# A change to a kernel

A Trainium2 kernel in raw Bass. Each change is traced through the code before it is run; then its result is given, and at the end why.

## The inputs

From the reference program:

~~~python
kernel_name = 'mk_decoder_preln_d2_seqx_r8_73dbb5'
~~~

The reference program's inputs, by name, type and shape:

~~~text
x: float32 [16, 56, 256]
ctx_2048: float32 [16, 1500, 256]
mask_BxSx4224_bf0: bool [16, 56, 528]
L0_attn_W_qkv: float32 [8192, 256]
L0_attn_W_z: float32 [4096, 256]
L0_attn_W_b: float32 [32, 256]
L0_attn_W_a: float32 [32, 256]
L0_attn_conv_w: float32 [8192, 4]
L0_attn_dt_bias: float32 [32]
L0_attn_A_log: float32 [32]
L0_attn_norm_w: float32 [128]
L0_attn_W_out: float32 [256, 4096]
L0_xattn_wq: float32 [256, 256]
L0_xattn_wk: float32 [256, 256]
L0_xattn_wv: float32 [256, 256]
L0_xattn_wo: float32 [256, 256]
L0_ffn_gate_w: float32 [8, 256]
L0_ffn_w1: float32 [8, 512, 256]
L0_ffn_w2: float32 [8, 256, 512]
L0_ffn_w3: float32 [8, 512, 256]
L1_attn_Wq: float32 [256, 256]
L1_attn_bq: float32 [256]
L1_attn_Wk: float32 [128, 256]
L1_attn_bk: float32 [128]
L1_attn_Wv: float32 [128, 256]
L1_attn_bv: float32 [128]
L1_attn_Wo: float32 [256, 256]
L1_attn_bo: float32 [256]
L1_attn_rand_matrix: float32 [8, 16]
L1_xattn_Wq: float32 [256, 2048]
L1_xattn_Wk: float32 [256, 512]
L1_xattn_Wv: float32 [256, 512]
L1_xattn_Wo: float32 [2048, 256]
L1_xattn_q_norm_w: float32 [128]
L1_xattn_k_norm_w: float32 [128]
L1_ffn_W_r: float32 [8, 256]
L1_ffn_b_r: float32 [8]
L1_ffn_W1: float32 [1024, 256]
L1_ffn_b1: float32 [1024]
L1_ffn_W2: float32 [256, 1024]
L1_ffn_b2: float32 [256]
L1_ffn_A1: float32 [8, 8, 256]
L1_ffn_B1: float32 [8, 1024, 8]
L1_ffn_A2: float32 [8, 8, 1024]
L1_ffn_B2: float32 [8, 256, 8]
~~~

## The kernel

This version passes the check below. Parts that the changes do not touch are left out, as marked.

~~~python
from collections import namedtuple
from contextlib import ExitStack
import numpy as np
import concourse.bass as bass
from concourse import mybir
F32 = mybir.dt.float32
F32R = mybir.dt.float32r
ALU = mybir.AluOpType
ACT = mybir.ActivationFunctionType
AX = mybir.AxisListType
BATCH, SEQ, HID = 16, 56, 256
PAIRS = BATCH // 2
PT = 2 * SEQ
TOK = BATCH * SEQ
HALF = TOK // 2
# ... lines 16 to 18 left out
SPLIT_TERMS = ((0, 0), (0, 1), (1, 0))
# ... lines 20 to 41 left out
def sb(nc, ctx, name, shape, dt=F32):
    return ctx.enter_context(nc.sbuf_tensor(f"{name}_sb", list(shape), dt))
# ... lines 44 to 49 left out
def sems(nc, ctx, tag, names, pairs=""):
    ctx.callback(nc.all_engine_barrier)
    found = [sem(nc, ctx, f"{tag}_{n}") for n in names.split()]
    found += [[sem(nc, ctx, f"{tag}_{n}{j}") for j in range(2)] for n in pairs.split()]
    return namedtuple("Semaphores", f"{names} {pairs}")(*found)
def load_constants(nc, k, t):
    with ExitStack() as ctx:
        s = sems(nc, ctx, "init", "loaded filled")
# ... lines 58 to 64 left out
        def _(pool):
            nc.gpsimd.memset(k.ones[:], 1.0).then_inc(s.filled, 1)
            nc.gpsimd.memset(k.minus_half[:], -0.5).then_inc(s.filled, 1)
            nc.gpsimd.memset(k.half[:], 0.5).then_inc(s.filled, 1)
            nc.gpsimd.memset(k.eps6[:], 1e-6).then_inc(s.filled, 1)
            pool.wait_ge(s.filled, 4)
def store_result(nc, k, out):
    with ExitStack() as ctx:
        s = sems(nc, ctx, "end", "stored")
# ... lines 74 to 78 left out
def layernorm(nc, k, tag, loads, early=()):
    with ExitStack() as ctx:
# ... lines 81 to 86 left out
        s = sems(nc, ctx, tag, "loaded stats meanvar var_ready rstd_ready xn_ready turned copied")
# ... lines 88 to 96 left out
        def _(dve):
# ... lines 98 to 105 left out
            for p in range(PAIRS):
                nc.vector.tensor_scalar(xn[:, p, :], k.x[:, p, :], meanvar[:, p, 0:1], rstd[:, p:p + 1],
                                        ALU.subtract, ALU.mult).then_inc(s.xn_ready, 1)
            for b in (1, 3):
                dve.wait_ge(s.turned, b + 1)
                nc.vector.tensor_copy(k.xnT[:, b % CC, (b // CC) * HALF:(b // CC + 1) * HALF],
                                      ps[:, b, 0:HALF]).then_inc(s.copied, 1)
# ... lines 113 to 118 left out
        def _(pe):
            for b in range(4):
# ... lines 121 to 125 left out
                last.then_inc(s.turned, 1)
        @block.scalar
        def _(act):
            for b in (0, 2):
                act.wait_ge(s.turned, b + 1)
                nc.scalar.copy(k.xnT[:, b % CC, (b // CC) * HALF:(b // CC + 1) * HALF],
                               ps[:, b, 0:HALF]).then_inc(s.copied, 1)
def overlap_view(tensor, base, count, width):
    first = tensor[:, base, 0:width]
    return bass.AP(tensor=first.tensor, offset=first.offset, ap=[list(first.ap[0]), [1, count], [1, width]])
def gdn_gates(nc, k, t):
    with ExitStack() as ctx:
# ... lines 138 to 151 left out
        s = sems(nc, ctx, "gg", "product expb onep a_ready absa expa lna rate dt_ready done")
# ... lines 153 to 162 left out
        def _(act):
# ... lines 164 to 169 left out
            nc.scalar.activation(ln_a[:], exp_a[:], ACT.Ln, bias=1.0).then_inc(s.lna, 1)
        @block.vector
        def _(dve):
            dve.wait_ge(s.expb, 1)
            nc.vector.tensor_tensor(a[:], psv[:, :, NV:2 * NV],
                                    rows[:, 0:NV].unsqueeze(1).broadcast_to([PT, PAIRS, NV]), ALU.add)\
# ... lines 176 to 184 left out
            nc.vector.scalar_tensor_tensor(out=dt[:], in0=a[:], scalar=0.0, in1=ln_a[:],
                                           op0=ALU.max, op1=ALU.add).then_inc(s.dt_ready, 1)
# ... lines 187 to 192 left out
def gdn_project(nc, k, t, grp, s, ctx):
# ... lines 194 to 216 left out
    def _(pe):
        def project(h, n, q):
# ... lines 219 to 221 left out
            for c in range(CC):
                last = nc.tensor.matmul(proj[:, q % 4, 0:HALF], wt[h % 2][:, q // 2, c, :],
                                        k.xnT[:, c, (q % 2) * HALF:(q % 2 + 1) * HALF],
# ... lines 225 to 268 left out
    def _(act):
        for h in range(GK):
# ... lines 271 to 273 left out
            for q in range(8):
                tile, half = q // 2, q % 2
# ... lines 276 to 280 left out
                src = proj[:, q % 4, 0:HALF]
                nc.scalar.copy(raw[:, tile, half * PAIRS:(half + 1) * PAIRS, KC - 1:],
                               src.rearrange("c (b t) -> c b t", t=SEQ))
                nc.scalar.mul(conv[:, h % 2, tile, half * HALF:(half + 1) * HALF], src,
                              wc[h % 2][:, tile, KC - 1:KC]).then_inc(s.evac, 1)
    @block.vector
    def _(dve):
        def convolve(h, n, tile):
            dve.wait_ge(s.evac, 8 * n + 2 * tile + 2)
            dst = conv[:, h % 2, tile, :].rearrange("c (b t) -> c b t", t=SEQ)
            for tap in range(KC - 1):
# ... lines 292 to 294 left out
                nc.vector.scalar_tensor_tensor(out=dst, in0=raw[:, tile, :, tap:tap + SEQ],
                                               scalar=wc[h % 2][:, tile, tap:tap + 1], in1=dst,
                                               op0=ALU.mult, op1=ALU.add).then_inc(done, 1)
# ... lines 298 to 312 left out
        def values(h, n, tiles):
# ... lines 314 to 322 left out
        for new, old, n in heads():
            for part in range(4):
                if old is not None:
# ... lines 326 to 329 left out
                    else:
                        values(old, n - 1, (2 * part - 4, 2 * part - 3))
# ... lines 332 to 334 left out
    def _(pool):
        for new, old, n in heads():
            if old is not None:
                pool.wait_ge(s.nsq_ready, n)
                pool.wait_ge(s.v_done, 4 * (n - 1))
                nc.gpsimd.tensor_tensor(nk[:], nsq[:, 0, :], k.half[0:PT, 0:PAIRS], ALU.pow).then_inc(s.roots, 1)
# ... lines 341 to 398 left out
def gdn_solve(nc, k, t, grp, s, ctx):
# ... lines 400 to 428 left out
    def _(sp):
        for half in range(2):
            for b in range(2):
                r0 = half * SEQ + b * BLK
                sp.dma_start(k.scratch_a[half, b].rearrange("m r c -> r m c"),
                             k.apt[r0:r0 + BLK, 0, :, r0:r0 + BLK]).then_inc(s.a_out, 16)
        sp.wait_ge(s.a_out, 64 * (grp + 1))
        for half in range(2):
            sp.dma_start(flat(asys[half * SYS:(half + 1) * SYS]),
                         k.scratch_a[half].rearrange("b m r c -> m b (r c)")).then_inc(s.a_in, 16)
# ... lines 439 to 441 left out
        for half in range(2):
            sp.dma_start(k.scratch_t[half].rearrange("b m r c -> m b (r c)"),
                         flat(tsys[half * SYS:(half + 1) * SYS])).then_inc(s.t_out, 16)
        sp.wait_ge(s.t_out, 32 * (grp + 1))
        sp.wait_ge(s.zeroed, grp + 1)
        for half in range(2):
            for b in range(2):
                r0 = half * SEQ + b * BLK
                sp.dma_start(k.tt[r0:r0 + BLK, :, r0:r0 + BLK],
                             k.scratch_t[half, b].rearrange("m r c -> r m c")).then_inc(s.t_in, 16)
    @block.gpsimd
    def _(pool):
# ... lines 454 to 457 left out
        nc.gpsimd.memset(k.gmtt[:], 0.0).then_inc(s.zeroed, 1)
# ... lines 459 to 466 left out
    def _(dve):
        dve.wait_ge(s.a_in, 32 * (grp + 1))
        dve.wait_ge(s.t_zero, 2 * grp + 2)
        for c in range(1, BLK):
# ... lines 471 to 476 left out
            nc.vector.tensor_reduce(tsys[:, :, 0:c, c], prod[:, :, 0:c, 0:c], AX.X, ALU.add)\
                .then_inc(s.solved, 1)
def gdn_output(nc, k, t, grp, s, ctx):
# ... lines 480 to 504 left out
    def _(pe):
        pe.wait_ge(s.wo_in, 16 * grp + 16)
        for i in range(UNITS + 6):
# ... lines 508 to 547 left out
            if 0 <= u < UNITS:
# ... lines 549 to 553 left out
                last.then_inc(s.turned, 1)
            u = i - 6
            if 0 <= u < UNITS:
                p, q, m = unit(u)
                pe.wait_ge(s.ogT, upto(u))
                if q == 0:
                    pe.wait_ge(s.added, grp * PAIRS + p)
# ... lines 561 to 566 left out
    def _(act):
        for i in range(UNITS + 6):
# ... lines 569 to 580 left out
            if 0 <= u < UNITS:
                act.wait_ge(s.turned, upto(u))
# ... lines 583 to 586 left out
    def _(dve):
# ... lines 588 to 593 left out
        for i in range(UNITS + 6):
            u = i
            if u < UNITS:
# ... lines 597 to 600 left out
                nc.vector.tensor_tensor(quad(d[:, u % 2, :]), k.v[:, q * 4:q * 4 + 4, p, :], quad(ps[0:PT, Y[u % 2], :]),
                                        ALU.subtract).then_inc(s.d_ready, 1)
            u = i - 1
            if 0 <= u < UNITS:
# ... lines 605 to 607 left out
                nc.vector.tensor_tensor(r[:], ps[0:PT, R[u % 2], :], d[:, u % 2, :], ALU.add).then_inc(s.r_ready, 1)
            u = i - 2
            if 0 <= u < UNITS:
                dve.wait_ge(s.w, upto(u))
                dve.wait_ge(s.o, upto(u - 1))
                nc.vector.tensor_tensor(w[:], ps[0:PT, W, :], y[:, u % 3, :], ALU.add).then_inc(s.w_ready, 1)
            u = i - 3
            if 0 <= u < UNITS:
                dve.wait_ge(s.osq, upto(u))
                dve.wait_ge(s.mean, upto(u - 1))
                nc.vector.tensor_reduce(ssq[:], quad(osq[:]), AX.X, ALU.add).then_inc(s.ssq_o, 1)
# ... lines 619 to 621 left out
            if 0 <= u < UNITS and u % 2:
                p = u // 2
                dve.wait_ge(s.out, upto(u))
                nc.vector.tensor_tensor(k.x[:, p, :], k.x[:, p, :], ps[0:PT, OUT, 0:HID], ALU.add)\
                    .then_inc(s.added, 1)
    @block.gpsimd
    def _(pool):
        pool.wait_ge(s.rq, 2 * grp + 2)
        for i in range(UNITS + 6):
            u = i - 3
            if 0 <= u < UNITS:
# ... lines 633 to 636 left out
                nc.gpsimd.tensor_tensor(eps[:], mean[:], k.eps6[0:PT, 0:4], ALU.add).then_inc(s.eps, 1)
# ... lines 638 to 643 left out
                pool.wait_ge(s.turned, upto(u - 1))
                nc.gpsimd.tensor_tensor(quad(ogn[:]), quad(og[:]), fac[:].unsqueeze(2).broadcast_to([PT, 4, 128]),
                                        ALU.mult).then_inc(s.ogn, 1)
def gated_delta_rule(nc, k, t):
    with ExitStack() as ctx:
        k.beta = sb(nc, ctx, "beta", [PT, PAIRS, NV])
        k.logdecay = sb(nc, ctx, "logdecay", [PT, PAIRS, NV])
        k.after = sb(nc, ctx, "after", [PT, PT])
# ... lines 652 to 655 left out
        k.v = sb(nc, ctx, "values", [PT, GV, PAIRS, 128])
# ... lines 657 to 663 left out
        s = sems(nc, ctx, "gdn", "evac projected squared v_done ssq gm_done kq_done conv_done nsq_ready "
                 "conv_step padded roots rnk2 lead a_out a_in solved t_out t_in t_zero zeroed prod "
                 "wz_in wo_in silu z y_ready d_ready y r r_ready w w_ready o og osq ogn ogT turned out added "
                 "gate ssq_o mean eps root fac rq", pairs="w_in v_turned emm u_ready dec_ready apt")
        with nc.Fori(0, GROUPS) as grp:
# ... lines 669 to 671 left out
            with ExitStack() as both:
                k.gate = sb(nc, both, "gates", [PT, UNITS, 512])
                k.wo = sb(nc, both, "gdn_wo", [128, GV, HID])
# ... lines 675 to 682 left out
def context_projections(nc, k, t):
    with ExitStack() as ctx:
# ... lines 685 to 690 left out
        s = sems(nc, ctx, "cp", "product even odd padded")
# ... lines 692 to 697 left out
        def _(pe):
            for n in range(16):
                if n >= 8:
                    pe.wait_ge((s.even, s.odd)[n % 2], (n - 8) // 2 + 1)
                if n < 8:
                    w, f, half = (wq, wk)[n // 4], n // 2 % 2, n % 2
                    for c in range(CC):
                        last = nc.tensor.matmul(ps[:, n, 0:HALF], w[:, c, f * 128:(f + 1) * 128],
                                                k.xnT[:, c, half * HALF:(half + 1) * HALF],
# ... lines 707 to 715 left out
        def evacuate(eng, n, copy, scaled):
            eng.wait_ge(s.product, n + 1)
            done = (s.even, s.odd)[n % 2]
            if n < 4:
                f, half = n // 2, n % 2
                scaled(k.qP[:, f, half * PAIRS:(half + 1) * PAIRS, 0:SEQ],
                       ps[:, n, 0:HALF].rearrange("d (b n) -> d b n", n=SEQ), 1 / 16).then_inc(done, 1)
            elif n < 8:
                copy(k.knT[:, n // 2 % 2, n % 2 * HALF:(n % 2 + 1) * HALF], ps[:, n, 0:HALF]).then_inc(done, 1)
# ... lines 725 to 735 left out
def context_softmax(nc, k, t):
# ... lines 737 to 741 left out
    with ExitStack() as ctx:
# ... lines 743 to 753 left out
        s = sems(nc, ctx, "cs", "scored negmax exped turned act_copied dve_copied rtotal pv o_ready o_turned oT_ready "
                 "projected added")
# ... lines 756 to 769 left out
        def _(pe):
# ... lines 771 to 788 left out
            def turn_probs(p, rounds):
                for r in rounds:
# ... lines 791 to 797 left out
                    last.then_inc(s.turned, 1)
            def values(p):
# ... lines 800 to 810 left out
            def turn_output(p):
                pe.wait_ge(s.o_ready, p + 1)
                pe.wait_ge(s.added, p)
# ... lines 814 to 822 left out
            for i in range(PAIRS + 2):
# ... lines 824 to 836 left out
                if old is not None:
                    values(old)
        def copy_probs(eng, copy, p, r, copied):
            tiles = range(r * QT, min(r * QT + QT, NT))
            n = KT if tiles[0] < NKT else SEQ
            eng.wait_ge(s.turned, 4 * p + r + 1)
            copy(pT[0:n, tiles[0]:tiles[-1] + 1, :].rearrange("q i n -> q (i n)"),
                 ps_t[0:n, r % 2, 0:len(tiles) * 128]).then_inc(copied, 1)
        @block.scalar
        def _(act):
            for i in range(PAIRS + 1):
# ... lines 848 to 851 left out
                if new is not None:
# ... lines 853 to 855 left out
                    nc.scalar.activation(prob[:].rearrange("q (i n) -> q i n", i=4), ps_s[:, :, 0:SPAN], ACT.Exp,
                                         bias=negmax[:, new % 2:new % 2 + 1],
                                         accum_out=total[:, new % 2:new % 2 + 1]).then_inc(s.exped, 1)
        @block.vector
        def _(dve):
            for i in range(PAIRS + 2):
# ... lines 862 to 871 left out
                if older is not None:
                    dve.wait_ge(s.projected, older + 1)
                    nc.vector.tensor_tensor(k.x[:, older, :], k.x[:, older, :], ps_x[0:PT, 0, HID:2 * HID], ALU.add)\
                        .then_inc(s.added, 1)
# ... lines 876 to 886 left out
def add_projection(nc, k, tag, w, srcT, chunks, bias=None):
    with ExitStack() as ctx:
        ps = pb(nc, ctx, f"{tag}_ps", 8)
        s = sems(nc, ctx, tag, "product biased added")
# ... lines 891 to 899 left out
        def _(dve):
            if bias is not None:
                nc.vector.tensor_tensor(k.x[:], k.x[:], bias.unsqueeze(1).broadcast_to([PT, PAIRS, HID]),
                                        ALU.add).then_inc(s.biased, 1)
                dve.wait_ge(s.biased, 1)
            for p in range(PAIRS):
                dve.wait_ge(s.product, p + 1)
                nc.vector.tensor_tensor(k.x[:, p, :], k.x[:, p, :], ps[0:PT, p, 0:HID], ALU.add)\
                    .then_inc(s.added, 1)
def context_attention(nc, k, t):
    with ExitStack() as ctx:
# ... lines 911 to 916 left out
        k.ca = sems(nc, ctx, "ca", "", pairs="t_in n_in")
        context_projections(nc, k, t)
        context_softmax(nc, k, t)
def route(nc, k, tag, norm_tag, weight, bias, experts=8, loads=(), awaited=None,
          pool_work=None, act_work=None):
    N = PAIRS * experts
    with ExitStack() as ctx:
        w = sb(nc, ctx, f"{tag}_w", [128, CC, experts])
        earlier = sb(nc, ctx, f"{tag}_earlier", [PT, experts * experts])
        brow = sb(nc, ctx, f"{tag}_brow", [PT, experts]) if bias is not None else None
# ... lines 927 to 932 left out
        more = sb(nc, ctx, f"{tag}_more", [PT, N, experts])
        same = sb(nc, ctx, f"{tag}_same", [PT, N, experts])
        tie = sb(nc, ctx, f"{tag}_tie", [PT, N, experts])
        before = sb(nc, ctx, f"{tag}_before", [PT, N, experts])
        operands = [(w[:], weight), (earlier[:], k.t["earlier"])]
        if bias is not None:
            operands.append((brow[:], bias))
        layernorm(nc, k, norm_tag, operands)
        ps = pb(nc, ctx, f"{tag}_ps", 1)
        s = sems(nc, ctx, tag, "product ex chain")
# ... lines 943 to 969 left out
        def _(dve):
# ... lines 971 to 977 left out
            raw = ps[0:PT, 0, 0:N].rearrange("q (p e) -> q p e", p=PAIRS)
            if bias is None:
                step(nc.vector.tensor_copy(logit[:], raw))
            else:
                step(nc.vector.tensor_tensor(logit[:], raw, brow[:].unsqueeze(1)
                                             .broadcast_to([PT, PAIRS, experts]), ALU.add))
# ... lines 984 to 986 left out
            step(nc.vector.tensor_tensor(shifted[:], logit[:], top[:].unsqueeze(2)
                                         .broadcast_to([PT, PAIRS, experts]), ALU.subtract))
            dve.wait_ge(s.ex, 1)
            step(nc.vector.tensor_reduce(total[:], ex[:], AX.X, ALU.add))
# ... lines 991 to 1003 left out
            step(nc.vector.tensor_tensor(before[:], more[:], tie[:], ALU.add))
            wait_all()
            step(nc.vector.tensor_reduce(k.rank[:].rearrange("q p e -> q (p e)"), before[:], AX.X, ALU.add))
def expert_weights(nc, k):
    with ExitStack() as ctx:
# ... lines 1009 to 1011 left out
        s = sems(nc, ctx, "ew", "picked total rtotal done")
        block = ctx.enter_context(nc.Block())
        @block.vector
        def _(dve):
# ... lines 1016 to 1018 left out
            nc.vector.tensor_reduce(total[:], picked[:], AX.X, ALU.add).then_inc(s.total, 1)
# ... lines 1020 to 1024 left out
def swiglu_split(nc, k, s, pool, e, j, step):
    SPLITS = 4
    cols = (slice(0, 2 * CC * F0), slice(2 * CC * F0, None))[step // 2]
    if step == 0:
        pool.wait_ge(s.raw_in, 16 * e + 16)
    high, low = k.ws[:, j, 0, cols], k.ws[:, j, 1, cols]
    if step % 2 == 0:
        nc.gpsimd.tensor_tensor(high, k.raw[:, cols], k.ones[:, 0:1].broadcast_to([128, high.shape[1]]),
                                ALU.mult).then_inc(s.split, 1)
    else:
        pool.wait_ge(s.split, SPLITS * e + step)
        nc.gpsimd.tensor_tensor(low, k.raw[:, cols], high, ALU.subtract).then_inc(s.split, 1)
def swiglu_experts(nc, k, t, s):
    FT = F0 // 128
    W13 = CC * F0
    with ExitStack() as ctx:
        gate = sb(nc, ctx, "sw_gate", [128, 2, HALF])
        hid = sb(nc, ctx, "sw_hid", [128, 2, HALF])
        hs = sb(nc, ctx, "sw_hs", [128, 2, 2, FT, TOK], F32R)
        up = pb(nc, ctx, "sw_up", 4)
# ... lines 1045 to 1048 left out
        w2 = [[k.ws[:, j, a, 2 * W13:].rearrange("c (k n) -> c k n", k=FT) for a in range(2)] for j in range(2)]
        Q = 2 * FT
        SPLITS = 4
        def tile(x, q):
            return x[:, q % FT, (q // FT) * HALF:(q // FT + 1) * HALF]
# ... lines 1054 to 1059 left out
        def _(pe):
            with pe.Fori(0, E0 // 2) as i:
                for j in range(2):
                    e = i * 2 + j
                    pe.wait_ge(s.split, SPLITS * e + 2)
                    for q in range(Q):
                        f, half = q % FT, q // FT
                        pe.wait_ge(s.hidden, Q * e + max(q - 1, 0))
                        for m in range(2):
                            terms = [(c, a, b) for c in range(CC) for a, b in SPLIT_TERMS]
                            for c, a, b in terms:
                                last = nc.tensor.matmul(up[:, (q % 2) * 2 + m, 0:HALF],
                                                        w13[j][a][m][:, c, f * 128:(f + 1) * 128],
                                                        k.xs[:, b, c, half * HALF:(half + 1) * HALF],
                                                        start=((c, a, b) == terms[0]), stop=((c, a, b) == terms[-1]))
                        last.then_inc(s.upped, 1)
                    pe.wait_ge(s.split, SPLITS * e + 4)
                    for p in range(PAIRS):
                        if p % HPAIRS == 0:
                            pe.wait_ge(s.high, Q * e + (p // HPAIRS + 1) * FT)
                            pe.wait_ge(s.low, Q * e + (p // HPAIRS + 1) * FT)
                        pe.wait_ge(s.added, PAIRS * e + max(p - 3, 0))
                        terms = [(f, a, b) for f in range(FT) for a, b in SPLIT_TERMS]
                        for f, a, b in terms:
                            last = nc.tensor.matmul(down[0:PT, p % 4, 0:HID], hs[:, j, a, f, p * PT:(p + 1) * PT],
                                                    w2[j][b][:, f, :], start=((f, a, b) == terms[0]),
                                                    stop=((f, a, b) == terms[-1]))
                        last.then_inc(s.used[j], 1)
        @block.scalar
        def _(act):
            with act.Fori(0, E0 // 2) as i:
                for j in range(2):
                    e = i * 2 + j
                    for q in range(Q + 1):
                        if q < Q:
                            act.wait_ge(s.upped, Q * e + q + 1)
                            act.wait_ge(s.hidden, Q * e + max(q - 1, 0))
                            nc.scalar.activation(gate[:, q % 2, :], up[:, (q % 2) * 2, 0:HALF], ACT.Silu)\
# ... lines 1098 to 1104 left out
        def _(dve):
            with dve.Fori(0, E0 // 2) as i:
                for j in range(2):
                    e = i * 2 + j
                    for q in range(Q + 1):
                        if q < Q:
# ... lines 1111 to 1113 left out
                            nc.vector.tensor_tensor(hid[:, q % 2, :], gate[:, q % 2, :],
                                                    up[:, (q % 2) * 2 + 1, 0:HALF], ALU.mult).then_inc(s.hidden, 1)
                        if q:
                            dve.wait_ge(s.high, Q * e + q)
                            nc.vector.tensor_tensor(tile(hs[:, j, 1], q - 1), hid[:, (q - 1) % 2, :],
                                                    tile(hs[:, j, 0], q - 1), ALU.subtract).then_inc(s.low, 1)
                    for p in range(PAIRS):
                        dve.wait_ge(s.used[j], PAIRS * i + p + 1)
                        nc.vector.scalar_tensor_tensor(out=k.x[:, p, :], in0=down[0:PT, p % 4, 0:HID],
                                                       scalar=k.wfull[:, p, bass.ds(e, 1)], in1=k.x[:, p, :],
                                                       op0=ALU.mult, op1=ALU.add).then_inc(s.added, 1)
# ... lines 1125 to 1136 left out
def routed_swiglu(nc, k, t):
    with ExitStack() as ctx:
# ... lines 1139 to 1146 left out
        s = sems(nc, ctx, "sw", "raw_in split first_high x_split upped gated hidden high low added", pairs="used")
# ... lines 1148 to 1155 left out
        def low_parts(pool):
            for n, (high, low, src) in enumerate(first):
                pool.wait_ge(s.first_high, n + 1)
                done, by = (s.x_split, 1) if n == 0 else (s.split, 2)
                nc.gpsimd.tensor_tensor(low, src, high, ALU.subtract).then_inc(done, by)
# ... lines 1161 to 1165 left out
def feature_products(nc, k, t):
# ... lines 1167 to 1171 left out
    with ExitStack() as ctx:
# ... lines 1173 to 1193 left out
        s = sems(nc, ctx, "fp", "loaded product biased chain ssqm norm rnorm turned copied feat argued ready sined")
# ... lines 1195 to 1202 left out
        def _(pe):
# ... lines 1204 to 1210 left out
            for turn in range(PAIRS + 1):
                if turn < PAIRS:
                    if turn >= 2:
                        pe.wait_ge(s.copied, turn - 1)
# ... lines 1215 to 1218 left out
                    last.then_inc(s.turned, 1)
# ... lines 1220 to 1222 left out
                pe.wait_ge(s.copied, p + 1)
# ... lines 1224 to 1230 left out
        def _(act):
            act.wait_ge(s.ssqm, 1)
            nc.scalar.activation(norm[:], ssqm[:], ACT.Sqrt).then_inc(s.norm, 1)
            for p in range(PAIRS):
                act.wait_ge(s.turned, p + 1)
                if p >= 2:
                    act.wait_ge(s.feat, p - 1)
                nc.scalar.copy(rotT[:, p % 2, :], ps[:, p % 2, 0:3 * PT]).then_inc(s.copied, 1)
# ... lines 1239 to 1241 left out
        def _(dve):
# ... lines 1243 to 1248 left out
            for p in range(PAIRS):
                dve.wait_ge(s.product, p + 1)
                nc.vector.tensor_tensor(by_pair(qk, p), ps[0:PT, p, 0:QKH * AD], brow[:, 0:QKH * AD], ALU.add)\
                    .then_inc(s.biased, 1)
                nc.vector.tensor_tensor(k.vals[:, p, :], ps[0:PT, p, QKH * AD:], brow[:, QKH * AD:], ALU.add)\
# ... lines 1254 to 1260 left out
            step(nc.vector.tensor_tensor(rot[:], turned_by[:], crossed[:], ALU.add))
            step(nc.vector.tensor_tensor(sq[:], rot[:], rot[:], ALU.mult))
            step(nc.vector.tensor_reduce(ssq[:], sq[:], AX.X, ALU.add))
# ... lines 1264 to 1276 left out
            step(nc.vector.tensor_scalar(near[:], arg[:], float(1 / (2 * np.pi)), MAGIC, ALU.mult, ALU.add))
            step(nc.vector.tensor_scalar(sq[:], near[:], -MAGIC, None, ALU.add))
            step(nc.vector.scalar_tensor_tensor(out=rot[:], in0=sq[:], scalar=-TWO_PI_HI, in1=arg[:],
                                                op0=ALU.mult, op1=ALU.add))
            step(nc.vector.scalar_tensor_tensor(out=crossed[:], in0=sq[:], scalar=-TWO_PI_LO, in1=rot[:],
                                                op0=ALU.mult, op1=ALU.add))
            nc.vector.tensor_scalar(near[:], crossed[:], PI, -PI, ALU.min, ALU.max).then_inc(s.ready, 1)
def feature_mix(nc, k, t):
    QN, KN = AH * AD, AHKV * AD
    with ExitStack() as ctx:
# ... lines 1287 to 1292 left out
        s = sems(nc, ctx, "fm", "prod scored prod2 mixed out back turned copied")
# ... lines 1294 to 1305 left out
        def _(dve):
            for p in range(PAIRS):
                dve.wait_ge(s.prod, p + 1)
                nc.vector.tensor_reduce(score[:, p % 2], prod[:, p % 2], AX.X, ALU.add).then_inc(s.scored, 1)
# ... lines 1310 to 1315 left out
                nc.vector.tensor_reduce(mixed[:, p], prod2[:], AX.X, ALU.add).then_inc(s.mixed, 1)
# ... lines 1317 to 1327 left out
        def _(pe):
            pe.wait_ge(s.back, 16)
            for b in range(4):
# ... lines 1331 to 1334 left out
                last.then_inc(s.turned, 1)
        @block.scalar
        def _(act):
            for b in range(4):
                act.wait_ge(s.turned, b + 1)
                nc.scalar.mul(k.oT[:, b % CC, (b // CC) * HALF:(b // CC + 1) * HALF], ps[:, b, 0:HALF],
                              2.0 / AD).then_inc(s.copied, 1)
def feature_attention(nc, k, t):
    with ExitStack() as ctx:
# ... lines 1344 to 1351 left out
        add_projection(nc, k, "fa_out", k.wo, k.oT, CC, bias=k.bo[:])
def split_piece(nc, k, pool, pre, n, slot):
# ... lines 1354 to 1357 left out
    nc.gpsimd.tensor_tensor(k.piece[:, slot, 1], k.raw[:], k.piece[:, slot, 0], ALU.subtract)\
        .then_inc(pre.split, 1)
def grouped_queries(nc, k, t, pre):
    QUADS = PAIRS * XKV
    with ExitStack() as ctx:
# ... lines 1363 to 1375 left out
        s = sems(nc, ctx, "gq", "product squared ssq mean rms normed turned weight copied")
# ... lines 1377 to 1380 left out
        def _(sp):
# ... lines 1382 to 1385 left out
            for p in range(PAIRS):
                sp.wait_ge(s.copied, XKV * (p + 1))
# ... lines 1388 to 1391 left out
        def _(pe):
            for u in range(QUADS + 2):
# ... lines 1394 to 1402 left out
                if v >= 0:
                    pe.wait_ge(s.normed, v + 1)
                    if v >= 2:
                        pe.wait_ge(s.copied, v - 1)
# ... lines 1407 to 1409 left out
                    last.then_inc(s.turned, 1)
        @block.scalar
        def _(act):
            act.wait_ge(s.weight, 1)
            for u in range(QUADS + 2):
# ... lines 1415 to 1423 left out
                if v >= 0:
                    p, g = v // XKV, v % XKV
                    act.wait_ge(s.turned, v + 1)
                    if p >= 2:
                        act.wait_ge(out[p % 2], 16 * (p // 2))
                    nc.scalar.mul(qT[:, p % 2, :, g * 4:(g + 1) * 4, :].rearrange("d j h n -> d h j n"),
                                  pt[:, v % 2, 0:4 * PT].rearrange("d (h j n) -> d h j n", h=4, j=2), nws[:]).then_inc(s.copied, 1)
# ... lines 1431 to 1442 left out
        def _(dve):
            nc.vector.scalar_tensor_tensor(out=nws[:], in0=nw[:, 0:1], scalar=float(XD) ** -0.5, in1=nw[:, 1:2],
                                           op0=ALU.mult, op1=ALU.mult).then_inc(s.weight, 1)
            for u in range(QUADS):
                if u == QUADS // 2:
                    dve.wait_ge(pre.w_high, 1)
                    nc.vector.tensor_tensor(k.wkv[:, 1], wraw[:], k.wkv[:, 0], ALU.subtract).then_inc(pre.w_split, 1)
# ... lines 1450 to 1452 left out
                nc.vector.tensor_reduce(ssq[:, u % 2, :], quad(sq[:]), AX.X, ALU.add).then_inc(s.ssq, 1)
# ... lines 1454 to 1456 left out
                nc.vector.tensor_scalar(mean[:, u % 2, :], ssq[:, u % 2, :], 1.0 / XD, 1e-6, ALU.mult, ALU.add)\
                    .then_inc(s.mean, 1)
                dve.wait_ge(s.rms, u + 1)
                if u >= 2:
                    dve.wait_ge(s.turned, u - 1)
# ... lines 1462 to 1464 left out
def grouped_softmax(nc, k, t, pre):
# ... lines 1466 to 1471 left out
    with ExitStack() as ctx:
# ... lines 1473 to 1493 left out
        s = sems(nc, ctx, "gx", "scored negmax exped rtotal probn pv stored projected added "
                 "k_ps v_ps k_sq k_ssq k_mean k_rms k_normed v_copied wo_in", pairs="q_in")
        turned = [sem(nc, ctx, f"gx_turned{j}") for j in range(2)]
        copied = [sem(nc, ctx, f"gx_copied{j}") for j in range(2)]
# ... lines 1498 to 1501 left out
        def plan(first, last):
# ... lines 1503 to 1507 left out
            def values(e):
                tasks.append(("values", e, 0, (n - 1) % 2, ((n + 1) // 2, n // 2)))
# ... lines 1510 to 1515 left out
            for e in range(2 * HP):
# ... lines 1517 to 1538 left out
                if e or not first:
                    values(e - 1)
# ... lines 1541 to 1552 left out
        def ending():
            tasks = [("turn_probs", -1, r, r % 2, r // 2) for r in range(ROUNDS)]
            return tasks + [("values", -1, 0, (ROUNDS - 1) % 2, ((ROUNDS + 1) // 2, ROUNDS // 2)), ("project", -1, 0, None, None)]
# ... lines 1556 to 1599 left out
        def _(pe):
# ... lines 1601 to 1608 left out
            def product(psum, slot, tile, w0):
                lo = tile % QT * KT
                terms = [(c, a, b) for c in range(CC) for a, b in SPLIT_TERMS]
                for c, a, b in terms:
                    last = nc.tensor.matmul(psum[0:KT, 0, :], piece[:, slot, a, c, lo:lo + KT],
                                            wkv[:, b, c, w0:w0 + 512], start=((c, a, b) == terms[0]),
                                            stop=((c, a, b) == terms[-1]))
                return last
            def turn_keys(tile, count, bank, use):
                pe.wait_ge(s.k_normed, count + 1)
                pe.wait_ge(copied[bank], use)
# ... lines 1620 to 1622 left out
                last.then_inc(turned[bank], 1)
            def task(i, kind, e, n, bank, use):
                j, h = e // HP % 2, e % HP
                step = 2 * HP * i + e
                if kind == "scores":
                    if h == 0:
                        pe.wait_ge(s.q_in[j], 16 * i + 16)
                        pe.wait_ge(s.v_copied, NKT * (2 * i + j + 1))
                        for b in range(2):
                            pe.wait_ge(copied[b], use[b])
# ... lines 1633 to 1647 left out
                elif kind == "turn_probs":
                    if n == 0:
                        pe.wait_ge(s.probn, step + 1)
                    pe.wait_ge(copied[bank], use)
# ... lines 1652 to 1655 left out
                    last.then_inc(turned[bank], 1)
                elif kind == "values":
                    pe.wait_ge(s.stored, step)
                    if e == 0:
                        pe.wait_ge(s.added, i)
                    for x in range(NKT):
                        if x == 0:
                            pe.wait_ge(copied[bank], use[bank] - 1)
                            pe.wait_ge(copied[1 - bank], use[1 - bank])
                        if x == (ROUNDS - 1) * QT:
                            pe.wait_ge(copied[bank], use[bank])
# ... lines 1667 to 1683 left out
        def copy_keys(eng, copy, slot, tile, bank, use):
            eng.wait_ge(turned[bank], use + 1)
            copy(kT[:, slot, :, tile * KT:(tile + 1) * KT],
                 ps_t[:, bank, 0:XKV * KT].rearrange("d (g n) -> d g n", g=XKV)).then_inc(copied[bank], 1)
        def copy_probs(eng, copy, r, bank, use):
            eng.wait_ge(turned[bank], use + 1)
            copy(pT[:, r * QT:(r + 1) * QT, :].rearrange("q x n -> q (x n)"), ps_t[0:KT, bank, 0:QT * PT])\
                .then_inc(copied[bank], 1)
        @block.scalar
        def _(act):
# ... lines 1694 to 1700 left out
            def task(i, kind, e, n, bank, use):
                j, h = e // HP % 2, e % HP
                step = 2 * HP * i + e
                if kind == "exp":
                    act.wait_ge(s.negmax, step + 1)
                    nc.scalar.activation(prob[:, e % 2, :].rearrange("q (b n) -> q b n", b=NKS), ps_s[0:PT, :, 0:KS],
                                         ACT.Exp, bias=negmax[:, e % 2:e % 2 + 1],
# ... lines 1708 to 1717 left out
                elif kind == "values":
# ... lines 1719 to 1740 left out
                pool.wait_ge(s.v_ps, QT * (n - 1))
                split_piece(nc, k, pool, pre, n, slot)
            for tile in range(NKT):
                root(tile)
                if tile % QT == QT - 1:
                    split(tile // QT + 2, tile // QT % 2)
            pairs(pool, task)
        @block.vector
        def _(dve):
            def sum_keys(count):
                dve.wait_ge(s.k_sq, count + 1)
                nc.vector.tensor_reduce(kssq[:], quad(ksq[:]), AX.X, ALU.add).then_inc(s.k_ssq, 1)
                dve.wait_ge(s.k_ssq, count + 1)
                nc.vector.tensor_scalar(kmean[:], kssq[:], 1.0 / XD, 1e-6, ALU.mult, ALU.add).then_inc(s.k_mean, 1)
            def scale_keys(count, tile):
                dve.wait_ge(s.k_rms, count + 1)
                nc.vector.tensor_tensor(quad(kn[:, tile % 2, :]), quad(ps_k[0:KT, 0, :]),
                                        krms[:].unsqueeze(2).broadcast_to([KT, 4, 128]), ALU.mult)\
                    .then_inc(s.k_normed, 1)
            def task(i, kind, e, n, bank, use):
                j, h = e // HP % 2, e % HP
                step = 2 * HP * i + e
                if kind == "scores":
                    dve.wait_ge(s.scored, step + 1)
                    nc.vector.tensor_reduce(negmax[:, e % 2:e % 2 + 1], ps_s[0:PT, :, 0:KS], AX.XY, ALU.max,
                                            negate=True).then_inc(s.negmax, 1)
                elif kind == "sum_keys":
                    sum_keys(key_tile(i, e, n)[1])
                elif kind == "scale_keys":
                    scale_keys(key_tile(i, e, n)[1], n)
                elif kind == "norm":
                    dve.wait_ge(s.exped, step + 1)
                    nc.vector.reciprocal(rtotal[:, e % 2:e % 2 + 1], total[:, e % 2:e % 2 + 1]).then_inc(s.rtotal, 1)
                    dve.wait_ge(s.rtotal, step + 1)
                    nc.vector.tensor_scalar_mul(prob[:, e % 2, :], prob[:, e % 2, :],
                                                rtotal[:, e % 2:e % 2 + 1]).then_inc(s.probn, 1)
                elif kind == "turn_probs" and dve_copies(n):
                    copy_probs(dve, nc.vector.tensor_copy, n, bank, use)
                elif kind == "project":
                    dve.wait_ge(s.projected, i)
                    nc.vector.tensor_tensor(k.x[:, i - 1, :], k.x[:, i - 1, :], ps_o[0:PT, 0, 0:HID], ALU.add)\
                        .then_inc(s.added, 1)
            for tile in range(NKT):
                sum_keys(tile)
                scale_keys(tile, tile)
                if tile and (tile - 1) % 2 == 1:
                    copy_keys(dve, nc.vector.tensor_copy, 0, tile - 1, 1, (tile - 1) // 2)
            copy_keys(dve, nc.vector.tensor_copy, 0, NKT - 1, 1, (NKT - 1) // 2)
            pairs(dve, task)
def grouped_attention(nc, k, t):
    k.scratch_q = nc.dram_tensor("scratch_q", [PAIRS, 128, 2, XH, SEQ], F32, kind="Internal").ap()
    with ExitStack() as ctx:
        k.wkv = sb(nc, ctx, "ga_wkv", [128, 2, CC, 2 * XKV * XD], F32R)
        k.raw = sb(nc, ctx, "ga_raw", [128, CC, KS])
        k.piece = sb(nc, ctx, "ga_piece", [128, 2, 2, CC, KS], F32R)
        pre = sems(nc, ctx, "ga", "raw_in split w_in w_high w_split")
        grouped_queries(nc, k, t, pre)
        grouped_softmax(nc, k, t, pre)
def lora_slots(nc, k, a1):
    ER = E1 * R1
    with ExitStack() as ctx:
        chosen = sb(nc, ctx, "ls_chosen", [PT, 2, PAIRS, E1])
        z = sb(nc, ctx, "ls_z", [PT, 2, PAIRS, 128])
        ps = pb(nc, ctx, "ls_ps", 1)
        pt = pb(nc, ctx, "ls_pt", 4)
        s = sems(nc, ctx, "ls", "product onehot chosen weight scaled zeroed masked turned copied low summed")
        block = ctx.enter_context(nc.Block())
        psv = ps[0:PT, 0, :].rearrange("q (p n) -> q p n", p=PAIRS)
        @block.gpsimd
        def _(pool):
            nc.gpsimd.memset(z[:], 0.0).then_inc(s.zeroed, 1)
        @block.tensor
        def _(pe):
            for p in range(PAIRS):
                for c in range(CC):
                    last = nc.tensor.matmul(psv[:, p, :], k.xnT[:, c, p * PT:(p + 1) * PT], a1[:, c, :],
                                            start=(c == 0), stop=(c == CC - 1))
# ... lines 1818 to 1824 stand in the diff
                    last.then_inc(s.turned, 1)
        @block.scalar
        def _(act):
            for n in range(4):
                act.wait_ge(s.turned, n + 1)
                nc.scalar.copy(k.zs[:, 0, n // 2, (n % 2) * HALF:(n % 2 + 1) * HALF], pt[:, n, 0:HALF])\
                    .then_inc(s.copied, 1)
        @block.vector
        def _(dve):
            for m in range(2):
                nc.vector.tensor_scalar(k.onehot[:, m], k.rank[:], float(m), None, ALU.is_equal).then_inc(s.onehot, 1)
                dve.wait_ge(s.onehot, m + 1)
                nc.vector.tensor_tensor(chosen[:, m], k.onehot[:, m], k.prob[:], ALU.mult).then_inc(s.chosen, 1)
                dve.wait_ge(s.chosen, m + 1)
                nc.vector.tensor_reduce(k.wchoice[:, m, :], chosen[:, m], AX.X, ALU.add).then_inc(s.weight, 1)
                nc.vector.tensor_scalar_mul(k.onehotw[:, m], chosen[:, m], LSCALE).then_inc(s.scaled, 1)
            dve.wait_ge(s.weight, 2)
            nc.vector.tensor_tensor(k.wsum[:], k.wchoice[:, 0, :], k.wchoice[:, 1, :], ALU.add).then_inc(s.summed, 1)
            dve.wait_ge(s.product, 1)
            dve.wait_ge(s.zeroed, 1)
            for m in range(2):
                for p in range(PAIRS):
                    nc.vector.scalar_tensor_tensor(out=z[:, m, p, 0:ER].rearrange("q (e r) -> q e r", r=R1),
# ... lines 1848 to 1853 stand in the diff
                nc.vector.tensor_tensor(k.zs[:, 1, n // 2, cols], pt[:, n, 0:HALF], k.zs[:, 0, n // 2, cols],
                                        ALU.subtract).then_inc(s.low, 1)
def lora_mlp(nc, k, w1s, b1xs, b1, w2a2, b2x, b2):
    FT = F1 // 128
    ER = E1 * R1
    with ExitStack() as ctx:
        hT = sb(nc, ctx, "lm_hT", [128, 2, FT, TOK])
        z2 = sb(nc, ctx, "lm_z2", [PT, PAIRS, 128])
        part = sb(nc, ctx, "lm_part", [PT, 2, ER])
        z2T = sb(nc, ctx, "lm_z2T", [128, TOK])
# ... lines 1864 to 1889 stand in the diff
                if n >= 2:
                    pe.wait_ge(s.parted, n - 1)
                for f in range(FT):
                    last = nc.tensor.matmul(down[0:PT, m, 0:HID + ER], hT[:, m, f, p * PT:(p + 1) * PT],
                                            w2a2[:, f, :], start=(f == 0), stop=(f == FT - 1))
                last.then_inc(s.downed, 1)
            for half in range(2):
                pe.wait_ge(s.summed, (half + 1) * HPAIRS)
                for e in range(HPAIRS):
                    last = nc.tensor.transpose(pt[:, half, e * PT:(e + 1) * PT], z2[:, half * HPAIRS + e, :],
                                               k.ident[0:PT, 0:PT])
                last.then_inc(s.turned, 1)
            for p in range(PAIRS):
                pe.wait_ge(s.copied, p // HPAIRS + 1)
                if p >= 4:
                    pe.wait_ge(s.added, p - 3)
                nc.tensor.matmul(up[0:PT, p % 4, 0:HID], z2T[:, p * PT:(p + 1) * PT], b2x[:],
# ... lines 1907 to 1917 stand in the diff
        @block.vector
        def _(dve):
# ... lines 1920 to 1925 stand in the diff
                dve.wait_ge(s.downed, n + 1)
                dve.wait_ge(s.weighed, PAIRS + n if m else p + 1)
                nc.vector.scalar_tensor_tensor(out=k.x[:, p, :], in0=down[0:PT, m, 0:HID],
                                               scalar=k.wchoice[:, m, p:p + 1], in1=k.x[:, p, :],
                                               op0=ALU.mult, op1=ALU.add).then_inc(s.weighed, 1)
                if n >= 2:
                    dve.wait_ge(s.summed, n // 2)
                nc.vector.tensor_tensor(part[:, m, :].rearrange("q (e r) -> q e r", r=R1),
                                        down[0:PT, m, HID:HID + ER].rearrange("q (e r) -> q e r", r=R1),
                                        k.onehotw[:, m, p, :].unsqueeze(2).broadcast_to([PT, E1, R1]), ALU.mult)\
                    .then_inc(s.parted, 1)
                if m:
                    dve.wait_ge(s.parted, n + 1)
                    nc.vector.tensor_tensor(z2[:, p, 0:ER], part[:, 0, :], part[:, 1, :], ALU.add).then_inc(s.summed, 1)
            dve.wait_ge(s.weighed, 3 * PAIRS)
            for p in range(PAIRS):
                dve.wait_ge(s.last, p + 1)
                nc.vector.tensor_tensor(k.x[:, p, :], k.x[:, p, :], up[0:PT, p % 4, 0:HID], ALU.add)\
                    .then_inc(s.added, 1)
def routed_lora(nc, k, t):
    with ExitStack() as ctx:
        k.t = t
        k.prob = sb(nc, ctx, "rl_prob", [PT, PAIRS, E1])
        k.rank = sb(nc, ctx, "rl_rank", [PT, PAIRS, E1])
        k.onehot = sb(nc, ctx, "rl_onehot", [PT, 2, PAIRS, E1])
        k.onehotw = sb(nc, ctx, "rl_onehotw", [PT, 2, PAIRS, E1])
        k.wchoice = sb(nc, ctx, "rl_wchoice", [PT, 2, PAIRS])
        k.wsum = sb(nc, ctx, "rl_wsum", [PT, PAIRS])
        k.zs = sb(nc, ctx, "rl_zs", [128, 2, 2, TOK], F32R)
        k.xs = sb(nc, ctx, "rl_xs", [128, 2, CC, TOK], F32R)
        ER, FT = E1 * R1, F1 // 128
        a1 = sb(nc, ctx, "rl_a1", [128, CC, ER])
        w1 = sb(nc, ctx, "rl_w1", [128, CC, F1])
        w1s = sb(nc, ctx, "rl_w1s", [128, 2, CC, F1], F32R)
        b1x = sb(nc, ctx, "rl_b1x", [128, F1])
        b1xs = sb(nc, ctx, "rl_b1xs", [128, 2, F1], F32R)
        b1 = sb(nc, ctx, "rl_b1", [128, FT])
        w2a2 = sb(nc, ctx, "rl_w2a2", [128, FT, HID + ER])
        b2x = sb(nc, ctx, "rl_b2x", [128, HID])
        b2 = sb(nc, ctx, "rl_b2", [PT, HID])
        s = sems(nc, ctx, "rl", "loaded high low")
        operands = ((a1, "l_a1"), (w1, "l_w1"), (b1x, "l_b1x"), (b1, "l_b1"), (w2a2, "l_w2a2"), (b2x, "l_b2x"),
                    (b2, "l_b2"))
        to_split = ((k.xs, k.xnT), (w1s, w1), (b1xs, b1x))
        def high_parts(act):
            for parts, src in to_split:
                if src is w1:
                    act.wait_ge(s.loaded, 16 * len(operands))
                nc.scalar.copy(parts[:, 0], src[:]).then_inc(s.high, 1)
        def low_parts(pool):
            for n, (parts, src) in enumerate(to_split):
                pool.wait_ge(s.high, n + 1)
                nc.gpsimd.tensor_tensor(parts[:, 1], src[:], parts[:, 0], ALU.subtract).then_inc(s.low, 1)
            pool.wait_ge(s.low, len(to_split))
        route(nc, k, "r1", "ln5", t["r1_w"], t["r1_b"], loads=[(dst[:], t[name], s.loaded) for dst, name in operands],
              awaited=(s.loaded, 16 * len(operands)), pool_work=low_parts,
              act_work=high_parts)
        lora_slots(nc, k, a1)
        lora_mlp(nc, k, w1s, b1xs, b1, w2a2, b2x, b2)
def decoder(nc, t, out, stages=range(6)):
    with ExitStack() as ctx:
        k = Shared()
        k.x = sb(nc, ctx, "x", [PT, PAIRS, HID])
        k.xnT = sb(nc, ctx, "xnT", [128, CC, TOK])
        k.ident = sb(nc, ctx, "ident", [128, 128])
        k.ones = sb(nc, ctx, "ones", [128, 128])
        k.minus_half = sb(nc, ctx, "minus_half", [128, 48])
        k.eps6 = sb(nc, ctx, "eps6", [128, 32])
        k.half = sb(nc, ctx, "half", [128, 8])
        load_constants(nc, k, t)
        sublayers = [gated_delta_rule, context_attention, routed_swiglu, feature_attention,
                     grouped_attention, routed_lora]
        for i in stages:
            sublayers[i](nc, k, t)
        store_result(nc, k, out)
def lay_out(**inputs):
    a = {n: np.asarray(v) for n, v in inputs.items()}
# ... lines 2003 to 2082 left out
~~~

## The check

Each version is built for the chip and then run in the instruction-level simulator with its race detector on. The run must end, and the outputs must be finite and agree with the reference within bounds. A version can fail by a data race, a semaphore race, a deadlock, NaN or inf, wrong values, a read of memory that it has not written, or a refusal by the build. The simulator fills memory that was never written with NaN and refuses most reads of bytes that still belong to an earlier tile.

## Change 1, to the kernel above

~~~diff
--- before.py
+++ after.py
@@ -1818,7 +1818,7 @@
             last.then_inc(s.product, 1)
             for m in range(2):
                 for half in range(2):
-                    pe.wait_ge(s.masked, (m + 1) * PAIRS)
+                    pe.wait_ge(s.masked, 2 * PAIRS + 1 if m else PAIRS)
                     for e in range(HPAIRS):
                         last = nc.tensor.transpose(pt[:, 2 * m + half, e * PT:(e + 1) * PT],
                                                    z[:, m, half * HPAIRS + e, :], k.ident[0:PT, 0:PT])
@@ -1848,6 +1848,9 @@
                                                    in0=psv[:, p, :].rearrange("q (e r) -> q e r", r=R1), scalar=LSCALE,
                                                    in1=k.onehot[:, m, p, :].unsqueeze(2).broadcast_to([PT, E1, R1]),
                                                    op0=ALU.mult, op1=ALU.mult).then_inc(s.masked, 1)
+            dve.wait_ge(s.masked, 2 * PAIRS)
+            nc.vector.tensor_tensor(z[:, 1, :, 0:ER], z[:, 1, :, 0:ER], z[:, 0, :, 0:ER], ALU.subtract)\
+                .then_inc(s.masked, 1)
             for n in range(4):
                 dve.wait_ge(s.copied, n + 1)
                 cols = slice((n % 2) * HALF, (n % 2 + 1) * HALF)
@@ -1864,26 +1867,35 @@
         up = pb(nc, ctx, "lm_up", 4)
         down = pb(nc, ctx, "lm_down", 2)
         pt = pb(nc, ctx, "lm_pt", 2)
-        s = sems(nc, ctx, "lm", "upped gelued downed weighed parted zeroed summed turned copied last added")
+        s = sems(nc, ctx, "lm", "upped differed based changed first_gelued gelued downed weighed parted zeroed summed turned copied last added")
         block = ctx.enter_context(nc.Block())
-        N = 4 * FT
+        N = 2 * FT
+        base = sb(nc, ctx, "lm_base", [128, 2, HALF])
+        both = sb(nc, ctx, "lm_both", [128, 2, HALF])
         @block.gpsimd
         def _(pool):
             nc.gpsimd.memset(z2[:], 0.0).then_inc(s.zeroed, 1)
         @block.tensor
         def _(pe):
             for n in range(N):
-                f, m, half = n // 4, n // 2 % 2, n % 2
-                if n >= 4:
-                    pe.wait_ge(s.gelued, n - 3)
+                f, half = n // 2, n % 2
                 cols = slice(half * HALF, (half + 1) * HALF)
+                if n >= 2:
+                    pe.wait_ge(s.based, n - 1)
                 terms = [(w1s[:, a, c, f * 128:(f + 1) * 128], k.xs[:, b, c, cols])
                          for c in range(CC) for a, b in SPLIT_TERMS]
-                terms += [(b1xs[:, a, f * 128:(f + 1) * 128], k.zs[:, b, m, cols]) for a, b in SPLIT_TERMS]
+                terms += [(b1xs[:, a, f * 128:(f + 1) * 128], k.zs[:, b, 0, cols]) for a, b in SPLIT_TERMS]
                 for x, (weight, values) in enumerate(terms):
-                    last = nc.tensor.matmul(up[:, n % 4, 0:HALF], weight, values, start=(x == 0),
+                    last = nc.tensor.matmul(up[:, n % 2, 0:HALF], weight, values, start=(x == 0),
                                             stop=(x == len(terms) - 1))
                 last.then_inc(s.upped, 1)
+                if n >= 2:
+                    pe.wait_ge(s.changed, n - 1)
+                for x, (a, b) in enumerate(SPLIT_TERMS):
+                    last = nc.tensor.matmul(up[:, 2 + n % 2, 0:HALF], b1xs[:, a, f * 128:(f + 1) * 128],
+                                            k.zs[:, b, 1, cols], start=(x == 0), stop=(x == len(SPLIT_TERMS) - 1))
+                last.then_inc(s.differed, 1)
+            pe.wait_ge(s.first_gelued, N)
             pe.wait_ge(s.gelued, N)
             for n in range(2 * PAIRS):
                 p, m = n // 2, n % 2
@@ -1907,11 +1919,17 @@
                                  start=True, stop=True).then_inc(s.last, 1)
         @block.scalar
         def _(act):
-            for n in range(N):
-                f, m, half = n // 4, n // 2 % 2, n % 2
-                act.wait_ge(s.upped, n + 1)
-                nc.scalar.activation(hT[:, m, f, half * HALF:(half + 1) * HALF], up[:, n % 4, 0:HALF],
-                                     ACT.Gelu_apprx_tanh, bias=b1[:, f:f + 1]).then_inc(s.gelued, 1)
+            for n in range(N + 1):
+                if n < N:
+                    f, half = n // 2, n % 2
+                    act.wait_ge(s.based, n + 1)
+                    nc.scalar.activation(hT[:, 0, f, half * HALF:(half + 1) * HALF], base[:, n % 2],
+                                         ACT.Gelu_apprx_tanh, bias=b1[:, f:f + 1]).then_inc(s.first_gelued, 1)
+                if n:
+                    f, half = (n - 1) // 2, (n - 1) % 2
+                    act.wait_ge(s.changed, n)
+                    nc.scalar.activation(hT[:, 1, f, half * HALF:(half + 1) * HALF], both[:, (n - 1) % 2],
+                                         ACT.Gelu_apprx_tanh, bias=b1[:, f:f + 1]).then_inc(s.gelued, 1)
             for half in range(2):
                 act.wait_ge(s.turned, half + 1)
                 nc.scalar.copy(z2T[:, half * HALF:(half + 1) * HALF], pt[:, half, 0:HALF]).then_inc(s.copied, 1)
@@ -1920,6 +1938,17 @@
             for p in range(PAIRS):
                 nc.vector.scalar_tensor_tensor(out=k.x[:, p, :], in0=b2[:], scalar=k.wsum[:, p:p + 1],
                                                in1=k.x[:, p, :], op0=ALU.mult, op1=ALU.add).then_inc(s.weighed, 1)
+            for n in range(N):
+                dve.wait_ge(s.upped, n + 1)
+                if n >= 2:
+                    dve.wait_ge(s.first_gelued, n - 1)
+                nc.vector.tensor_copy(base[:, n % 2], up[:, n % 2, 0:HALF]).then_inc(s.based, 1)
+                dve.wait_ge(s.based, n + 1)
+                dve.wait_ge(s.differed, n + 1)
+                if n >= 2:
+                    dve.wait_ge(s.gelued, n - 1)
+                nc.vector.tensor_tensor(both[:, n % 2], up[:, 2 + n % 2, 0:HALF], base[:, n % 2], ALU.add)\
+                    .then_inc(s.changed, 1)
             dve.wait_ge(s.zeroed, 1)
             for n in range(2 * PAIRS):
                 p, m = n // 2, n % 2
~~~

### Trace

1. The diff, hunk by hunk.
 - `lora_slots` PE: the wait before the `m = 1` transposes becomes `2 * PAIRS + 1`; `m = 0` keeps `PAIRS`. Semaphore `masked`, banks `pt` 0 to 3.
 - `lora_slots` DVE: a new wait on `masked` and an in-place subtract on `z[:, 1, :, 0:ER]`, with one more `masked` increment.
 - `lora_mlp` setup: semaphores `differed based changed first_gelued`, `N = 2 * FT`, SBUF tiles `base` and `both` of `[128, 2, HALF]`.
 - PE: base product into `up` bank `n % 2`, difference product into bank `2 + n % 2`.
 - ACT: both gelus now read SBUF, the second one trip late.
 - DVE: copy `up` to `base`, then add the difference into `both`.

2. `masked` counts. PAIRS = 8. DVE issues 8 increments for m = 0, 8 for m = 1, then one: 17. PE at m = 0 waits for 8, so all of `z[:, 0]` is written. At m = 1 it waits for 17, reached only after the subtract. Every increment is DVE's, in FIFO order, so no other engine can meet either wait.

3. The subtract reads what DVE has just written. `dve.wait_ge(s.masked, 2 * PAIRS)` stands directly in front and covers all 16 writes, so the stale read that the Trainium skill's VectorE page describes for back-to-back DVE instructions does not arise. Input and output patterns are identical, so each element is overwritten only by its own result. PE may be reading `z[:, 0]` at that time, but the subtract only reads it. No conflict.

4. Could `lora_slots` deadlock? DVE next waits `copied >= 1`. That needs ACT's copy of `turned >= 1`, which needs PE's `masked >= 8`. For n = 2, `copied >= 3` needs `masked >= 17`, already issued. Columns ER to 127 of both halves stay zero from the memset. The chain runs through.

5. Values. `zs[:, :, 0]` holds z0 split, and `zs[:, :, 1]` now holds z1 - z0 split by the unchanged copy and subtract. Original slot 1 was W·x + B·z1. The new slot 1 is (W·x + B·z0) + B·(z1 - z0), the same quantity up to fp32 rounding. Slot 0 is unchanged. Does the split still serve the difference? High is rounded to F32R and low is `pt` minus high, so the three terms keep the same relative accuracy. After this point `k.wchoice` and `k.onehotw` weight the two hT slots as before, and hT still carries full activations, not differences.

6. PE and `up` banks, by hand.
 - n = 0: base into bank 0, `upped` 1; difference into bank 2, `differed` 1.
 - n = 1: banks 1 and 3.
 - n = 2: bank 0 again, after `based >= 1`, which is the copy of n = 0. Bank 2 again after `changed >= 1`, the add of n = 0.
 - n = 5: bank 1 after `based >= 4`, the copy of n = 3; bank 3 after `changed >= 4`.
 - Last, n = N - 1: waits N - 2 for both, the drain of n = N - 3.
 DVE reads bank `n % 2` after `upped >= n + 1` and bank `2 + n % 2` after `differed >= n + 1`, both attached to the last matmul of their group. Each group has its own bank and starts with `start`, so no open group loses its bits. PE never writes the bank that DVE is reading. ACT no longer touches `up`.

7. Slot reuse in `base`. The copy at n = 2 overwrites slot 0. ACT's reader of n = 0 is covered by `first_gelued >= 1`. What about DVE's own add of n = 0, which also reads slot 0? No wait names `changed` there. Between them stands the copy of n = 1, followed by `dve.wait_ge(s.based, 2)`. VectorE is strict FIFO, so completion of that copy, issued after the add, also puts the add behind. For general n, the wait `based >= n` inside trip n - 1 precedes the copy of n and follows the add of n - 2. Ordered without a direct wait.

8. Slot reuse in `both`. The add at n = 2 waits `gelued >= 1`, and the first `gelued` increment is ACT's read of index 0. At n = 5 it waits 4, the read of index 3, same slot. The add also reads the fresh `base[:, n % 2]`, after `based >= n + 1`. Both the read-after-write and the reuse hold.

9. ACT by hand. Trip 0: `based >= 1`, gelu 0 of slot 0. Trip 1: `based >= 2`, gelu 1, then `changed >= 1`, second gelu of index 0 from `both[:, 0]`. Trip N: only `changed >= N`, index N - 1. Totals: `first_gelued` N and `gelued` N. Every (m, f, half) of hT is written once: index n gives f = n // 2, half = n % 2.

10. Is there a cycle? Add n needs `gelued >= n - 1`, issued in ACT trip n - 1, which needs `based >= n` and `changed >= n - 1`: both earlier DVE work. Copy n needs `first_gelued >= n - 1`, from ACT trip n - 2, whose first half comes after trip n - 3's second, needing `changed >= n - 3`. PE trip n needs only DVE trip n - 2. Every edge points backward.

11. Hand-over to the later phase. PE waits `first_gelued >= N` and `gelued >= N` before reading hT, covering both slots. Final matmuls overwrite `up` banks 0 to 3; `gelued >= N` implies `changed >= N`, hence every DVE read of `up` is finished. `weighed` counts are untouched: the new loop adds none, and `downed` is awaited only after it, while PE needs that loop first. Consistent.

12. Legality. The DVE add has one PSUM input and one SBUF input; the SBUF side of every instruction starts at partition 0. Outputs go to SBUF in fp32. Matmul width is 448 fp32, within one bank. ACT reads a [128, 448] SBUF tile with a `[128, 1]` bias as before.

13. Space and scope. The two tiles add 2 * 2 * 448 * 4 = 7168 bytes per partition; F1 is not printed, so the total cannot be formed. Both tiles are entered after `nc.Block()` and so are released before the block closes. Nothing is allocated in between, and the barrier in `sems` runs before older tiles go, so no one else receives those bytes while the engines work. Four more semaphores are a small growth against the 256 on the core, of which some are reserved.

14. Weighing. No fault was found in counts, banks, order or algebra. The riskiest new access is the copy into `base[:, n % 2]` over DVE's own earlier read, closed by `dve.wait_ge(s.based, n + 1)` of the previous trip. Remaining doubt lies in the unprinted space total and in the allocation inside the block. The forecast is that the version passes.

Verdict before the run: it passes the check (chance of passing: 88 in 100).

### Result

The version passed the check. It also gave the right result on a Trainium2 chip.

## Why change 1 passed

A near version failed with a data race:

~~~text
PsumBankConflict: PSUM bank conflict (core 0): Activation READ(lm_up) and the earlier DVE READ(lm_up) both use PSUM bank 0, partitions 0-31, and nothing orders them: the earlier instruction is DVE instruction #2968 and engine Activation is only synchronized with DVE instructions through #2959.
Prior Instruction I-14813 : DVE TensorCopy wait:S[lm_upped]>=1 out=[dt.float32@lm_base_sb_set:[[896, 128], [1, 448]]] in=[dt.float32@lm_up_set:[[2048, 128], [1, 448]]]  update:S[lm_based]++1
[cut]
~~~

From that version to this one:

~~~diff
--- before.py
+++ after.py
@@ -1882,5 +1882,4 @@
                 cols = slice(half * HALF, (half + 1) * HALF)
                 if n >= 2:
-                    pe.wait_ge(s.first_gelued, n - 1)
                     pe.wait_ge(s.based, n - 1)
                 terms = [(w1s[:, a, c, f * 128:(f + 1) * 128], k.xs[:, b, c, cols])
@@ -1924,6 +1923,6 @@
                 if n < N:
                     f, half = n // 2, n % 2
-                    act.wait_ge(s.upped, n + 1)
-                    nc.scalar.activation(hT[:, 0, f, half * HALF:(half + 1) * HALF], up[:, n % 2, 0:HALF],
+                    act.wait_ge(s.based, n + 1)
+                    nc.scalar.activation(hT[:, 0, f, half * HALF:(half + 1) * HALF], base[:, n % 2],
                                          ACT.Gelu_apprx_tanh, bias=b1[:, f:f + 1]).then_inc(s.first_gelued, 1)
                 if n:
@@ -1942,4 +1941,6 @@
             for n in range(N):
                 dve.wait_ge(s.upped, n + 1)
+                if n >= 2:
+                    dve.wait_ge(s.first_gelued, n - 1)
                 nc.vector.tensor_copy(base[:, n % 2], up[:, n % 2, 0:HALF]).then_inc(s.based, 1)
                 dve.wait_ge(s.based, n + 1)
~~~

The change could most easily have broken in `up` bank 0. In the near version the base product has two consumers there, DVE's copy into `base` and the first gelu, and both become ready at `upped >= 1`.

In the near version ACT waited `act.wait_ge(s.upped, n + 1)` and read `up[:, n % 2, 0:HALF]`. DVE's `tensor_copy` waited on the same count and read the same bank. The message names this pair: an Activation READ against DVE instruction #2968, the `TensorCopy` with `wait:S[lm_upped]>=1`. ACT was synchronized with DVE only through #2959, so nothing ordered the two.

The deciding rule is in the message and on the Trainium skill's PSUM page: two engines on one bank and quadrant must be ordered, reads against reads included.

This version keeps it with `act.wait_ge(s.based, n + 1)` and the source `base[:, n % 2]`. ACT starts after the copy has finished and reads SBUF, so DVE is the only reader of `up` in this loop. The new reader of `base` makes slot reuse a hazard, which `dve.wait_ge(s.first_gelued, n - 1)` closes before the copy of n overwrites the slot of n - 2.

The trace in hindsight. The forecast was right. Step 6 decided it: the banks are drained by DVE alone and "ACT no longer touches `up`". Step 7 covers the reuse of `base` with `first_gelued >= 1` at n = 2. Step 14 ranks DVE's own earlier read of `base` as the riskiest access; the near version's run points instead to the shared PSUM read, which step 6 had already closed. The run settles the doubts left in step 14, the unprinted space total and the allocation after `nc.Block()`: the version built and passed.

To carry over. When a change gives a PSUM product a second consumer on another engine, check that the two reads of that bank are ordered, even though neither writes. If one consumer is moved to an SBUF copy, check the wait for the copy and the wait that protects the copy's slot from reuse.
